# A change to a kernel

A Trainium2 kernel in Tile for eight cores. Each change is traced through the code before it is run; then its result is given, and at the end why.

## The inputs

From the reference program:

~~~python
kernel_name = 'mk_conv_preact_d1_conv_nchw64_r2_bae7de'
_drawn_inputs = setup_float32
def setup_float32(seed: int=0):
    np.random.seed(seed)
    _w = jnp.asarray
    def _rec_inputs():
        import jax
        import jax.numpy as jnp
        _gk = jax.random.key(0)
        x = -9.26e-05 + 0.9999 * jax.random.normal(jax.random.fold_in(_gk, 1), (16, 32, 96, 96), jnp.float32)
        return x
    x = _rec_inputs()
    def _L0_conv_setup():
        import jax, jax.numpy as jnp
        import numpy as np
        NUM_FEAT = 32
        N_EXPERTS = 7
        RES_SCALE = 1.0
        def _conv2d_same(x_nchw, w_oihw, b):
            y = jax.lax.conv_general_dilated(x_nchw, w_oihw, window_strides=(1, 1), padding='SAME', dimension_numbers=('NCHW', 'OIHW', 'NCHW'))
            return y + b[None, :, None, None]
        key = jax.random.key(0)
        ks = jax.random.split(key, 12)
        B, C, H, W = (16, NUM_FEAT, 96, 96)
        s = 0.05
        inp = {'x': jax.random.normal(ks[0], (B, C, H, W), jnp.float32), 'conv1_w': jax.random.normal(ks[1], (C, C, 3, 3), jnp.float32) * s, 'conv1_b': jax.random.normal(ks[2], (C,), jnp.float32) * s, 'conv2_w': jax.random.normal(ks[3], (C, C, 3, 3), jnp.float32) * s, 'conv2_b': jax.random.normal(ks[4], (C,), jnp.float32) * s, 'experts_w1': jax.random.normal(ks[5], (N_EXPERTS, C, C, 3, 3), jnp.float32) * s, 'experts_b1': jax.random.normal(ks[6], (N_EXPERTS, C), jnp.float32) * s, 'experts_w2': jax.random.normal(ks[7], (N_EXPERTS, C, C, 3, 3), jnp.float32) * s, 'experts_b2': jax.random.normal(ks[8], (N_EXPERTS, C), jnp.float32) * s, 'gate_w': jax.random.normal(ks[9], (N_EXPERTS, C), jnp.float32) * (1.0 / np.sqrt(C)), 'gate_b': jax.random.normal(ks[10], (N_EXPERTS,), jnp.float32) * 0.01}
        return inp
    _L0_conv_all = _L0_conv_setup()
    _L0_conv_in = {k: v for k, v in _L0_conv_all.items() if k in ('conv1_w', 'conv1_b', 'conv2_w', 'conv2_b', 'experts_w1', 'experts_b1', 'experts_w2', 'experts_b2', 'gate_w', 'gate_b')}
    del _L0_conv_all
    return {'x': x, 'L0_conv_conv1_w': _L0_conv_in['conv1_w'], 'L0_conv_conv1_b': _L0_conv_in['conv1_b'], 'L0_conv_conv2_w': _L0_conv_in['conv2_w'], 'L0_conv_conv2_b': _L0_conv_in['conv2_b'], 'L0_conv_experts_w1': _L0_conv_in['experts_w1'], 'L0_conv_experts_b1': _L0_conv_in['experts_b1'], 'L0_conv_experts_w2': _L0_conv_in['experts_w2'], 'L0_conv_experts_b2': _L0_conv_in['experts_b2'], 'L0_conv_gate_w': _L0_conv_in['gate_w'], 'L0_conv_gate_b': _L0_conv_in['gate_b']}
def setup_float32(seed=0):
    import zlib
    import numpy as np
    out = dict(_drawn_inputs(seed))
    spreads = {}
    factors = {'L0_conv_conv1_b': 3.598,
     'L0_conv_experts_b1': 8.0,
     'L0_conv_experts_b2': 5.905,
     'L0_conv_gate_w': 64.0,
     'L0_conv_gate_b': 36.976}
    for name, (base, spread) in spreads.items():
        noise = np.random.default_rng([zlib.crc32(name.encode()), seed]).standard_normal(out[name].shape)
        drawn = base * np.exp(spread * noise) if base else spread * noise
        out[name] = jnp.asarray(drawn.astype(out[name].dtype))
    for name, factor in factors.items():
        out[name] = (out[name] * factor).astype(out[name].dtype)
    return out
def setup_inputs():
    return {k: jnp.asarray(v).astype(jnp.bfloat16) for k, v in setup_float32(0).items()}
~~~

## The kernel

This version passes the check below.

~~~python
import numpy as np
from concourse import mybir
from concourse.libnrt import PhysicalAddress, get_dma_mask_from_physical, logical_to_physical_core_id
F32 = mybir.dt.float32
BF = mybir.dt.bfloat16
ACT = mybir.ActivationFunctionType
ALU = mybir.AluOpType
ET = mybir.EngineType
C, H, W = 32, 96, 96
HW = H * W
CHUNKS = ([4, 4, 8, 8], [8, 8, 4, 4])
WP, C0 = 100, 2
FRAC = 1728 / 9216
T0 = 2
def input_shard_spec():
    return {"x": (("core_a", "core_b", "hbm"), None, None, None)}
def kernel(tc, ins, outs):
    nc = tc.nc
    x, out = ins["x"], outs[0]
    p = lambda k: ins["L0_conv_" + k]
    sel_np = (np.arange(128)[:, None] % 32 == np.arange(128)[None, :] % 32).astype(np.float32) * FRAC
    mk_np = np.zeros((128, 24), np.float32)
    for q in range(128):
        mk_np[q, q // 32] = 1.0 / FRAC
        mk_np[q, 8 + 4 + q // 32] = 1.0 / FRAC
        if q < 8:
            mk_np[q, 16 + q] = 1.0
    consts_dram = nc.inline_tensor(np.concatenate([sel_np, mk_np], axis=1).astype(np.float32), name="selconst")
    import contextlib
    with contextlib.ExitStack() as es:
        cp = es.enter_context(tc.sbuf_pool(name="cp", bufs=1))
        ps1p = es.enter_context(tc.psum_pool(name="ps1p", bufs=4))
        ps2p = es.enter_context(tc.psum_pool(name="ps2p", bufs=1))
        psm = es.enter_context(tc.psum_pool(name="psm", bufs=1))
        order = [(s, k) for s in range(2) for k in range(len(CHUNKS[s]))]
        slots = {}
        for s, k in order:
            slots[s, k] = cp.tile([128, 8, CHUNKS[s][k] * W], BF, name=f"slot{s}_{k}")
        cc = es.enter_context(
            tc.collective(
                replica_groups=[list(range(8))], shared_outs=[slots[o][:] for o in order], sems=len(order)
            )
        )
        manual = contextlib.ExitStack()
        manual.enter_context(tc.manual_schedule())
        S = [cp.tile([128, 24 * W], BF, name=f"S{s}") for s in range(2)]
        X4 = [cp.tile([128, 51, WP], BF, name=f"X4_{s}") for s in range(2)]
        Y4 = [cp.tile([128, 51, W], BF, name=f"Y4_{s}") for s in range(2)]
        def chunk_view(dram, s, k):
            r = CHUNKS[s][k]
            row0 = 4 * sum(CHUNKS[s][:k])
            return dram[:, row0 : row0 + 4 * r, :].rearrange("c (i r) w -> i c (r w)", i=4)
        def foff(s, k):
            return sum(CHUNKS[s][:k]) * W
        def load_S(s, k, eng):
            r = CHUNKS[s][k]
            eng.dma_start(out=S[s][:, foff(s, k) : foff(s, k) + r * W], in_=chunk_view(x[s], s, k))
        def load_X(s, lo, hi, eng):
            v = x[s].rearrange("c (t j) w -> j c t w", j=2)
            for j in range(2):
                eng.dma_start(
                    out=X4[s][32 * j : 32 * j + 32, lo + T0 : hi + T0, C0 : C0 + W], in_=v[j, :, lo:hi, :]
                )
        def zero_pads(s):
            nc.vector.memset(X4[s][:, :, C0 - 1 : C0 + W + 1 : W + 1], 0.0)
            nc.vector.memset(X4[s][0:64, 0:2, C0 : C0 + W], 0.0)
            nc.vector.memset(X4[s][0:64, 50:51, C0 : C0 + W], 0.0)
            nc.vector.memset(X4[s][64:128, 0:1, C0 : C0 + W], 0.0)
            nc.vector.memset(X4[s][64:128, 49:51, C0 : C0 + W], 0.0)
        wraw = [cp.tile([128, 2, 288], BF, name=f"wraw{ci}") for ci in (1, 2)]
        we = [p(f"experts_w{ci}").rearrange("e o i h w -> (e o) (i h w)") for ci in (1, 2)]
        wb = [p(f"conv{ci}_w").rearrange("o i h w -> o (i h w)") for ci in (1, 2)]
        gb = cp.tile([128, 7], BF, name="gb")
        cst = cp.tile([128, 152], F32, name="cst")
        sel = cst[:, 0:128]
        bt = cp.tile([8, 2, 32], BF, name="bt")
        load_S(0, 0, nc.sync)
        load_S(0, 1, nc.scalar)
        nc.scalar.dma_start(out=gb[:], in_=p("gate_b")[:].rearrange("(o e) -> o e", o=1).broadcast_to([128, 7]))
        load_S(0, 2, nc.sync)
        load_S(0, 3, nc.sync)
        nc.sync.dma_start(out=wraw[0][:, 0, :], in_=we[0][0:128, :])
        nc.sync.dma_start(out=wraw[0][0:96, 1, :], in_=we[0][128:224, :])
        load_X(0, 0, 10, nc.sync)
        load_X(0, 10, 18, nc.sync)
        load_X(0, 18, 34, nc.sync)
        load_X(0, 34, 48, nc.sync)
        for k in range(len(CHUNKS[1])):
            load_S(1, k, nc.sync)
        load_X(1, 0, 18, nc.sync)
        load_X(1, 18, 34, nc.sync)
        load_X(1, 34, 48, nc.sync)
        nc.gpsimd.dma_start(out=cst[:], in_=consts_dram[:])
        nc.gpsimd.dma_start(out=wraw[0][96:128, 1, :], in_=wb[0])
        dum = cp.tile([128, 1], F32, name="dum")
        epst = cp.tile([128, 1], F32, name="epst")
        zw = cp.tile([128, 640], BF, name="zw")
        nc.vector.memset(dum[:], 1.0)
        nc.vector.memset(epst[:], 1e-5)
        nc.vector.memset(zw[:], 0.0)
        nc.scalar.activation(dum[:], dum[:], ACT.Exp)
        zero_pads(0)
        zero_pads(1)
        for s in range(2):
            nc.vector.memset(Y4[s][0:64, T0 - 1 : T0, :], 0.0)
            nc.vector.memset(Y4[s][64:128, T0 + 47 : T0 + 48, :], 0.0)
        warm_ps = ps2p.tile([128, 2, 512], F32, name="ps2")
        def warm(n):
            for _ in range(n):
                nc.tensor.matmul(warm_ps[:, 0, :], lhsT=zw[:, 512:640], rhs=zw[:, 0:512], start=True, stop=True)
        warm(10)
        nmax = cp.tile([128, 1], F32, name="nmax")
        ex = cp.tile([128, 8], F32, name="ex")
        esum = cp.tile([128, 1], F32, name="esum")
        rs = cp.tile([128, 1], F32, name="rs")
        gp = cp.tile([128, 3], F32, name="gp")
        gpx = cp.tile([128, 3, 8], F32, name="gpx")
        GRb = [cp.tile([128, 32], BF, name=f"GRb{k}") for k in range(2)]
        btf = cp.tile([8, 2, 4, 32], F32, name="btf")
        ST = [dict() for _ in range(2)]
        DV = [(0, 384), (768, 384), (1152, 384), (1536, 288), (1824, 288)]
        AC = [(384, 384), (2112, 192)]
        def stats_dve(s, b):
            if "st" not in ST[s]:
                ST[s]["st"] = cp.tile([128, len(DV), 6], F32, name=f"st{s}")
            o, n = DV[b]
            nc.vector.bn_stats(out=ST[s]["st"][:, b, :], in_=S[s][:, o : o + n])
        def stats_act(s, b):
            if "ac" not in ST[s]:
                ST[s]["ac"] = cp.tile([128, 2, 2], F32, name=f"ac{s}")
                ST[s]["junk"] = cp.tile([128, 384], BF, name=f"junk{s}")
            ac, junk = ST[s]["ac"], ST[s]["junk"]
            o, n = AC[b]
            sc = 1.0 / (HW * FRAC)
            nc.scalar.activation(junk[:, 0:n], S[s][:, o : o + n], ACT.Copy, scale=sc, accum_out=ac[:, b, 0:1])
            nc.scalar.activation(
                junk[:, 0:n], S[s][:, o : o + n], ACT.Square, scale=float(np.sqrt(sc)), accum_out=ac[:, b, 1:2]
            )
        def stats_comb(s):
            mv = cp.tile([128, 2], F32, name=f"mv{s}")
            nc.vector.bn_aggr(out=mv[:], in_=ST[s]["st"][:].rearrange("p a b -> p (a b)"))
            nc.vector.scalar_tensor_tensor(
                out=mv[:, 1:2], in0=mv[:, 0:1], scalar=mv[:, 0:1], in1=mv[:, 1:2], op0=ALU.mult, op1=ALU.add
            )
            ST[s]["mv"] = mv
        def stats_mm(s):
            ac, mv = ST[s]["ac"], ST[s]["mv"]
            sps = psm.tile([128, 512], F32, name="bps")
            for i, rhs in enumerate((ac[:, 0, :], ac[:, 1, :], mv[:])):
                nc.tensor.matmul(sps[:, 0:2], lhsT=sel, rhs=rhs, start=(i == 0), stop=(i == 2))
            ST[s]["sps"] = sps
        def stats_var(s):
            sps = ST[s]["sps"]
            ms = cp.tile([128, 2], F32, name=f"ms{s}")
            var = cp.tile([128, 1], F32, name=f"var{s}")
            nc.vector.tensor_copy(ms[:], sps[:, 0:2])
            nc.vector.tensor_scalar(out=var[:], in0=ms[:, 0:1], scalar1=ms[:, 0:1], scalar2=None, op0=ALU.mult)
            nc.vector.tensor_scalar(
                out=var[:], in0=var[:], scalar1=ms[:, 1:2], scalar2=0.0, op0=ALU.subtract, op1=ALU.min
            )
            nc.scalar.activation(var[:], var[:], ACT.Sqrt, bias=epst[:], scale=-1.0)
            ST[s].update(ms=ms, var=var)
        def stats_r(s):
            r = cp.tile([128, 1], F32, name=f"r{s}")
            nc.vector.reciprocal(r[:], ST[s]["var"][:])
            ST[s]["r"] = r
        def pads(s):
            m = ST[s]["ms"]
            for pa, pb, a, b in ((0, 64, 0, 2), (64, 128, 0, 1), (0, 64, 50, 51), (64, 128, 49, 51)):
                v = X4[s][pa:pb, a:b, C0 : C0 + W]
                nc.vector.tensor_scalar(out=v, in0=v, scalar1=m[pa:pb, 0:1], scalar2=None, op0=ALU.add)
            v = X4[s][:, :, C0 - 1 : C0 + W + 1 : W + 1]
            nc.vector.tensor_scalar(out=v, in0=v, scalar1=m[:, 0:1], scalar2=None, op0=ALU.add)
        def mean_split(s):
            mh = cp.tile([128, 2], BF, name=f"mh{s}")
            m = ST[s]["ms"][:, 0:1]
            nc.vector.tensor_scalar(out=mh[:, 0:1], in0=m, scalar1=-1.0, scalar2=None, op0=ALU.mult)
            nc.vector.scalar_tensor_tensor(
                out=mh[:, 1:2], in0=m, scalar=-1.0, in1=mh[:, 0:1], op0=ALU.mult, op1=ALU.subtract
            )
            ST[s]["mh"] = mh
        def copy_half(s, lo, hi):
            nc.vector.tensor_copy(
                X4[s][64:128, lo + T0 - 1 : hi + T0 - 1, C0 : C0 + W], X4[s][0:64, lo + T0 : hi + T0, C0 : C0 + W]
            )
        wps = psm.tile([128, 512], F32, name="wps")
        def mix(ci):
            wv = wraw[ci][:].rearrange("p k (i a) -> p k a i", a=9)
            wacc = wps[:, 192 * ci : 192 * ci + 192].rearrange("p (d j o) -> p d j o", d=3, j=2)
            for g, j in ((3, 0), (0, 1)):
                nc.tensor.matmul(
                    wacc[32 * g : 32 * g + 32, :, j, :], lhsT=zw[:, 0:32], rhs=zw[:, 0:96], start=True, stop=True
                )
            for step in range(12):
                for g in range(4):
                    steps = [(j, d, k) for j in range(2) if 0 <= g - j <= 2 for d in range(3) for k in range(2)]
                    if step >= len(steps):
                        continue
                    j, d, k = steps[step]
                    nc.tensor.matmul(
                        wacc[32 * g : 32 * g + 32, d, j, :], lhsT=wv[:, k, (g - j) * 3 + d, :], rhs=GRb[k][:],
                        start=(k == 0), stop=(k == 1),
                    )
        W1 = [cp.tile([128, 3, 2, 32], BF, name=f"W1_{s}") for s in range(2)]
        W2 = cp.tile([128, 3, 2, 32], BF, name="W2")
        kb = [cp.tile([128, 1], F32, name=f"kb{ci}") for ci in range(2)]
        def scale_w1(s):
            nc.vector.tensor_scalar(
                out=W1[s][:].rearrange("p a b c -> p (a b c)"), in0=wps[:, 0:192], scalar1=ST[s]["r"][:],
                scalar2=None, op0=ALU.mult,
            )
        def kbias(ci):
            bps = psm.tile([128, 512], F32, name="bps")
            nc.tensor.matmul(
                bps[:, 0:1], lhsT=btf[:, ci].rearrange("p a b -> p (a b)"), rhs=gp[0:8, 2:3], start=True, stop=True
            )
            nc.vector.tensor_copy(kb[ci][:], bps[:, 0:1])
        O = {o: slots[o][:, 0, :] for o in order}
        XR = [cp.tile([128, 24 * W], BF, name=f"XR{s}") for s in range(2)]
        def bias1_mm(s):
            mh = ST[s]["mh"]
            ps = psm.tile([128, 512], F32, name="bps")
            for di in range(3):
                for h in range(2):
                    for g in range(4):
                        nc.tensor.matmul(
                            ps[32 * g : 32 * g + 32, 0:1], lhsT=W1[s][:, di, 0, :], rhs=mh[:, h : h + 1],
                            start=(di == 0 and h == 0), stop=(di == 2 and h == 1), skip_group_check=True,
                        )
            ST[s]["bps"] = ps
        def bias1(s):
            b1 = cp.tile([128, 1], F32, name=f"b1_{s}")
            nc.vector.tensor_tensor(out=b1[:], in0=ST[s]["bps"][:, 0:1], in1=kb[0][:], op=ALU.add)
            ST[s]["b1"] = b1
        def residual_coef(s):
            r, ms = ST[s]["r"], ST[s]["ms"]
            r1 = cp.tile([128, 1], F32, name=f"r1_{s}")
            be = cp.tile([128, 1], F32, name=f"be_{s}")
            nc.vector.tensor_scalar(out=r1[:], in0=r[:], scalar1=1.0, scalar2=None, op0=ALU.add)
            nc.vector.scalar_tensor_tensor(
                out=be[:], in0=ms[:, 0:1], scalar=r[:], in1=kb[1][:], op0=ALU.mult, op1=ALU.subtract
            )
            ST[s].update(r1=r1, be=be)
        def residual(s, a, b):
            nc.vector.tensor_scalar(
                out=XR[s][:, a:b], in0=S[s][:, a:b], scalar1=ST[s]["r1"][:], scalar2=ST[s]["be"][:], op0=ALU.mult,
                op1=ALU.subtract,
            )
        G1 = [(1, -1), (0, 0), (1, 0), (0, 1)]
        DX = [(1, slice(0, 96), slice(0, 96)), (0, slice(1, 96), slice(0, 95)), (2, slice(0, 95), slice(1, 96))]
        def conv1_mm(s, t, n):
            ps = ps1p.tile([128, 512], F32, name="ps1")
            acc = ps[:, 0 : n * W].rearrange("p (n w) -> p n w", w=W)
            for d in range(3):
                for g, (j, sh) in enumerate(G1):
                    a = t + sh + T0
                    nc.tensor.matmul(
                        acc[32 * g : 32 * g + 32], lhsT=W1[s][:, d, j, :],
                        rhs=X4[s][:, a : a + n, C0 - 1 + d : C0 - 1 + d + W],
                        start=(d == 0), stop=(d == 2), skip_group_check=True,
                    )
            return ps
        def evac1(s, ps, t, n, eng, pa=0, pb=128, skip=0):
            n -= skip
            dst = Y4[s][pa:pb, t + skip + T0 : t + skip + n + T0, :].rearrange("p n w -> p (n w)")
            src = ps[pa:pb, skip * W : (skip + n) * W]
            b1 = ST[s]["b1"][pa:pb, :]
            if eng is nc.scalar:
                nc.scalar.activation(dst, src, ACT.Relu, bias=b1)
            else:
                nc.vector.tensor_scalar(out=dst, in0=src, scalar1=b1, scalar2=0.0, op0=ALU.add, op1=ALU.max)
        def piece(s, t):
            ps = conv1_mm(s, t, 4)
            if t == 44:
                evac1(s, ps, t, 4, nc.scalar, 0, 64)
                evac1(s, ps, t, 3, nc.vector, 64, 128)
            else:
                evac1(s, ps, t, 4, nc.scalar)
        def head(s):
            a = conv1_mm(s, -1, 5)
            return a
        def head_evac(s, a):
            evac1(s, a, -1, 5, nc.scalar, 64, 128)
            evac1(s, a, -1, 5, nc.vector, 0, 64, skip=1)
        def conv2_mm(s, k):
            r = CHUNKS[s][k]
            n = r // 2
            tb = 2 * sum(CHUNKS[s][:k])
            ps = ps2p.tile([128, 2, 512], F32, name="ps2")
            for par, (j, sh) in enumerate([(1, -1), (0, 0)]):
                acc = ps[:, par, 0 : n * W].rearrange("p (n w) -> p n w", w=W)
                for di, (d, oc, ic) in enumerate(DX):
                    for i in range(4):
                        a = tb + i * n + sh + T0
                        nc.tensor.matmul(
                            acc[32 * i : 32 * i + 32, :, oc],
                            lhsT=W2[:, d, j, :],
                            rhs=Y4[s][:, a : a + n, ic],
                            start=(di == 0),
                            stop=(di == 2),
                            skip_group_check=True,
                        )
            return ps
        def conv2_add(s, k, ps):
            r = CHUNKS[s][k]
            n = r // 2
            o = foff(s, k)
            nc.vector.tensor_tensor(
                out=O[s, k].rearrange("p (n b w) -> p n b w", b=2, w=W),
                in0=ps[:, :, 0 : n * W].rearrange("p b (n w) -> p n b w", w=W),
                in1=XR[s][:, o : o + r * W].rearrange("p (n b w) -> p n b w", b=2, w=W),
                op=ALU.add,
            )
        stats_dve(0, 0)
        stats_dve(0, 1)
        nc.vector.tensor_reduce(out=nmax[:], in_=gb[:], axis=mybir.AxisListType.X, op=ALU.max, negate=True)
        nc.scalar.activation(ex[:, 0:7], gb[:], ACT.Exp, bias=nmax[:], accum_out=esum[:])
        nc.gpsimd.tensor_copy(ex[:, 7:8], esum[:])
        stats_act(0, 0)
        stats_act(0, 1)
        nc.scalar.activation(dum[:], dum[:], ACT.Sqrt)
        stats_dve(0, 2)
        nc.vector.reciprocal(rs[:], esum[:])
        for k in range(3):
            nc.gpsimd.tensor_tensor(
                out=gpx[:, k, :], in0=ex[:], in1=cst[:, 128 + 8 * k : 136 + 8 * k], op=ALU.mult
            )
        stats_dve(0, 3)
        stats_dve(0, 4)
        stats_comb(0)
        nc.vector.tensor_reduce(out=gp[:], in_=gpx[:], axis=mybir.AxisListType.X, op=ALU.add)
        nc.vector.tensor_scalar(out=gp[:], in0=gp[:], scalar1=rs[:], scalar2=None, op0=ALU.mult)
        for k in range(2):
            nc.vector.tensor_scalar(
                out=GRb[k][:], in0=cst[:, 0:32], scalar1=gp[:, k : k + 1], scalar2=None, op0=ALU.mult
            )
        nc.gpsimd.dma_start(out=wraw[1][:, 0, :], in_=we[1][0:128, :])
        nc.gpsimd.dma_start(out=wraw[1][0:96, 1, :], in_=we[1][128:224, :])
        nc.gpsimd.dma_start(out=wraw[1][96:128, 1, :], in_=wb[1])
        for ci in (1, 2):
            nc.gpsimd.dma_start(out=bt[0:7, ci - 1, :], in_=p(f"experts_b{ci}")[:, :])
            nc.gpsimd.dma_start(out=bt[7:8, ci - 1, :], in_=p(f"conv{ci}_b").rearrange("(u o) -> u o", u=1))
        for g in range(4):
            nc.gpsimd.tensor_copy(btf[:, :, g, :], bt[:])
        stats_mm(0)
        warm(2)
        mix(0)
        warm(2)
        stats_var(0)
        mean_split(0)
        copy_half(0, 0, 10)
        stats_r(0)
        scale_w1(0)
        pads(0)
        kbias(0)
        bias1_mm(0)
        h0 = head(0)
        bias1(0)
        head_evac(0, h0)
        p4 = conv1_mm(0, 4, 4)
        evac1(0, p4, 4, 4, nc.vector)
        mix(1)
        nc.scalar.activation(W2[:].rearrange("p a b c -> p (a b c)"), wps[:, 192:384], ACT.Copy)
        kbias(1)
        copy_half(0, 10, 18)
        piece(0, 8)
        residual_coef(0)
        residual(0, 0, 768)
        ps = conv2_mm(0, 0)
        conv2_add(0, 0, ps)
        copy_half(0, 18, 34)
        piece(0, 12)
        piece(0, 16)
        residual(0, 768, 2304)
        ps = conv2_mm(0, 1)
        conv2_add(0, 1, ps)
        copy_half(0, 34, 48)
        stats_dve(1, 0)
        piece(0, 20)
        stats_act(1, 0)
        stats_dve(1, 1)
        piece(0, 24)
        stats_act(1, 1)
        stats_dve(1, 2)
        piece(0, 28)
        stats_dve(1, 3)
        stats_dve(1, 4)
        piece(0, 32)
        stats_comb(1)
        ps = conv2_mm(0, 2)
        stats_mm(1)
        conv2_add(0, 2, ps)
        stats_var(1)
        copy_half(1, 0, 18)
        piece(0, 36)
        mean_split(1)
        stats_r(1)
        scale_w1(1)
        pads(1)
        piece(0, 40)
        piece(0, 44)
        copy_half(1, 18, 34)
        residual_coef(1)
        bias1_mm(1)
        h1 = head(1)
        bias1(1)
        head_evac(1, h1)
        ps = conv2_mm(0, 3)
        conv2_add(0, 3, ps)
        piece(1, 4)
        residual(1, 0, 2304)
        copy_half(1, 34, 48)
        piece(1, 8)
        piece(1, 12)
        piece(1, 16)
        ps = conv2_mm(1, 0)
        conv2_add(1, 0, ps)
        piece(1, 20)
        piece(1, 24)
        piece(1, 28)
        piece(1, 32)
        ps = conv2_mm(1, 1)
        conv2_add(1, 1, ps)
        piece(1, 36)
        piece(1, 40)
        ps = conv2_mm(1, 2)
        conv2_add(1, 2, ps)
        piece(1, 44)
        ps = conv2_mm(1, 3)
        conv2_add(1, 3, ps)
        manual.close()
        for arm in tc.SwitchCoreId([ET.Pool, ET.SP]):
            rank = arm.logical % 8
            base = arm.logical - rank
            phys = lambda rr: logical_to_physical_core_id(base + rr, arm.node_id_4)
            if rank == 0:
                inc = sum(bin(get_dma_mask_from_physical(phys(rr), phys(0))).count("1") for rr in range(1, 8))
                cc.wait_entry_barrier(synchronizes=[slots[order[0]][:, 1:8, :]])
                for n, (s, k) in enumerate(order):
                    nc.sync.dma_start(out=chunk_view(out[s], s, k), in_=O[s, k])
                    cc.wait_inc(cc.sems[n], inc, acquire=[slots[s, k][:, 1:8, :]])
                    r = CHUNKS[s][k]
                    row0 = 4 * sum(CHUNKS[s][:k])
                    ov = out.rearrange("(q v) c h w -> v c q (h w)", v=2)[s]
                    for i in range(4):
                        f0 = (row0 + i * r) * W
                        nc.sync.dma_start(
                            out=ov[:, 1:8, f0 : f0 + r * W], in_=slots[s, k][32 * i : 32 * i + 32, 1:8, :]
                        )
            else:
                dst = PhysicalAddress.from_phys(phys(0) % 128)
                mask = get_dma_mask_from_physical(phys(rank), phys(0))
                for n, (s, k) in enumerate(order):
                    cc.remote_dma(
                        slots[s, k][:, rank, :], O[s, k], remote_sem=cc.sems[n], pid=dst.pnc, routing_id=dst.rid,
                        dma_engine_mask=mask,
                    )
~~~

## The check

Each version is built for the chip and then run in the instruction-level simulator with its race detector on. The run must end, and the outputs must be finite and agree with the reference within bounds. A version can fail by a data race, a semaphore race, a deadlock, NaN or inf, wrong values, a read of memory that it has not written, or a refusal by the build. The simulator fills memory that was never written with NaN and refuses most reads of bytes that still belong to an earlier tile. Tile gives a tile its slot at its first write; tiles of one tag take their slots in the order in which the code first writes them, while other ready work may be reordered; a deadlock over slots is found when the kernel is built.

## Change 1, to the kernel above

~~~diff
--- before.py
+++ after.py
@@ -8,9 +8,9 @@
 ET = mybir.EngineType
 C, H, W = 32, 96, 96
 HW = H * W
-CHUNKS = ([4, 4, 8, 8], [8, 8, 4, 4])
+CHUNKS = ([4] * 6, [4] * 6)
 WP, C0 = 100, 2
-FRAC = 1728 / 9216
+FRAC = 1 / 4
 T0 = 2
 def input_shard_spec():
     return {"x": (("core_a", "core_b", "hbm"), None, None, None)}
@@ -30,7 +30,7 @@
     with contextlib.ExitStack() as es:
         cp = es.enter_context(tc.sbuf_pool(name="cp", bufs=1))
         ps1p = es.enter_context(tc.psum_pool(name="ps1p", bufs=4))
-        ps2p = es.enter_context(tc.psum_pool(name="ps2p", bufs=1))
+        ps2p = es.enter_context(tc.psum_pool(name="ps2p", bufs=2))
         psm = es.enter_context(tc.psum_pool(name="psm", bufs=1))
         order = [(s, k) for s in range(2) for k in range(len(CHUNKS[s]))]
         slots = {}
@@ -74,11 +74,8 @@
         cst = cp.tile([128, 152], F32, name="cst")
         sel = cst[:, 0:128]
         bt = cp.tile([8, 2, 32], BF, name="bt")
-        load_S(0, 0, nc.sync)
-        load_S(0, 1, nc.scalar)
-        nc.scalar.dma_start(out=gb[:], in_=p("gate_b")[:].rearrange("(o e) -> o e", o=1).broadcast_to([128, 7]))
-        load_S(0, 2, nc.sync)
-        load_S(0, 3, nc.sync)
+        for k in range(len(CHUNKS[0])):
+            load_S(0, k, nc.sync)
         nc.sync.dma_start(out=wraw[0][:, 0, :], in_=we[0][0:128, :])
         nc.sync.dma_start(out=wraw[0][0:96, 1, :], in_=we[0][128:224, :])
         load_X(0, 0, 10, nc.sync)
@@ -90,8 +87,14 @@
         load_X(1, 0, 18, nc.sync)
         load_X(1, 18, 34, nc.sync)
         load_X(1, 34, 48, nc.sync)
+        def load_b(ci):
+            nc.gpsimd.dma_start(out=bt[0:7, ci - 1, :], in_=p(f"experts_b{ci}")[:, :])
+            nc.gpsimd.dma_start(out=bt[7:8, ci - 1, :], in_=p(f"conv{ci}_b").rearrange("(u o) -> u o", u=1))
+        nc.gpsimd.dma_start(out=gb[:], in_=p("gate_b")[:].rearrange("(o e) -> o e", o=1).broadcast_to([128, 7]))
         nc.gpsimd.dma_start(out=cst[:], in_=consts_dram[:])
         nc.gpsimd.dma_start(out=wraw[0][96:128, 1, :], in_=wb[0])
+        load_b(1)
+        load_b(2)
         dum = cp.tile([128, 1], F32, name="dum")
         epst = cp.tile([128, 1], F32, name="epst")
         zw = cp.tile([128, 640], BF, name="zw")
@@ -104,11 +107,11 @@
         for s in range(2):
             nc.vector.memset(Y4[s][0:64, T0 - 1 : T0, :], 0.0)
             nc.vector.memset(Y4[s][64:128, T0 + 47 : T0 + 48, :], 0.0)
-        warm_ps = ps2p.tile([128, 2, 512], F32, name="ps2")
+        warm_ps = ps2p.tile([128, 2, 256], F32, name="ps2")
         def warm(n):
             for _ in range(n):
-                nc.tensor.matmul(warm_ps[:, 0, :], lhsT=zw[:, 512:640], rhs=zw[:, 0:512], start=True, stop=True)
-        warm(10)
+                nc.tensor.matmul(warm_ps[:].rearrange("p a b -> p (a b)"), lhsT=zw[:, 512:640], rhs=zw[:, 0:512], start=True, stop=True)
+        warm(12)
         nmax = cp.tile([128, 1], F32, name="nmax")
         ex = cp.tile([128, 8], F32, name="ex")
         esum = cp.tile([128, 1], F32, name="esum")
@@ -118,24 +121,10 @@
         GRb = [cp.tile([128, 32], BF, name=f"GRb{k}") for k in range(2)]
         btf = cp.tile([8, 2, 4, 32], F32, name="btf")
         ST = [dict() for _ in range(2)]
-        DV = [(0, 384), (768, 384), (1152, 384), (1536, 288), (1824, 288)]
-        AC = [(384, 384), (2112, 192)]
         def stats_dve(s, b):
             if "st" not in ST[s]:
-                ST[s]["st"] = cp.tile([128, len(DV), 6], F32, name=f"st{s}")
-            o, n = DV[b]
-            nc.vector.bn_stats(out=ST[s]["st"][:, b, :], in_=S[s][:, o : o + n])
-        def stats_act(s, b):
-            if "ac" not in ST[s]:
-                ST[s]["ac"] = cp.tile([128, 2, 2], F32, name=f"ac{s}")
-                ST[s]["junk"] = cp.tile([128, 384], BF, name=f"junk{s}")
-            ac, junk = ST[s]["ac"], ST[s]["junk"]
-            o, n = AC[b]
-            sc = 1.0 / (HW * FRAC)
-            nc.scalar.activation(junk[:, 0:n], S[s][:, o : o + n], ACT.Copy, scale=sc, accum_out=ac[:, b, 0:1])
-            nc.scalar.activation(
-                junk[:, 0:n], S[s][:, o : o + n], ACT.Square, scale=float(np.sqrt(sc)), accum_out=ac[:, b, 1:2]
-            )
+                ST[s]["st"] = cp.tile([128, 6, 6], F32, name=f"st{s}")
+            nc.vector.bn_stats(out=ST[s]["st"][:, b, :], in_=S[s][:, 384 * b : 384 * b + 384])
         def stats_comb(s):
             mv = cp.tile([128, 2], F32, name=f"mv{s}")
             nc.vector.bn_aggr(out=mv[:], in_=ST[s]["st"][:].rearrange("p a b -> p (a b)"))
@@ -144,21 +133,19 @@
             )
             ST[s]["mv"] = mv
         def stats_mm(s):
-            ac, mv = ST[s]["ac"], ST[s]["mv"]
             sps = psm.tile([128, 512], F32, name="bps")
-            for i, rhs in enumerate((ac[:, 0, :], ac[:, 1, :], mv[:])):
-                nc.tensor.matmul(sps[:, 0:2], lhsT=sel, rhs=rhs, start=(i == 0), stop=(i == 2))
+            nc.tensor.matmul(sps[:, 0:2], lhsT=sel, rhs=ST[s]["mv"][:], start=True, stop=True)
             ST[s]["sps"] = sps
         def stats_var(s):
             sps = ST[s]["sps"]
-            ms = cp.tile([128, 2], F32, name=f"ms{s}")
+            ms = cp.tile([128, 1], F32, name=f"ms{s}")
             var = cp.tile([128, 1], F32, name=f"var{s}")
-            nc.vector.tensor_copy(ms[:], sps[:, 0:2])
-            nc.vector.tensor_scalar(out=var[:], in0=ms[:, 0:1], scalar1=ms[:, 0:1], scalar2=None, op0=ALU.mult)
+            nc.vector.tensor_scalar(out=var[:], in0=sps[:, 0:1], scalar1=sps[:, 0:1], scalar2=None, op0=ALU.mult)
+            nc.vector.tensor_copy(ms[:], sps[:, 0:1])
             nc.vector.tensor_scalar(
-                out=var[:], in0=var[:], scalar1=ms[:, 1:2], scalar2=0.0, op0=ALU.subtract, op1=ALU.min
-            )
-            nc.scalar.activation(var[:], var[:], ACT.Sqrt, bias=epst[:], scale=-1.0)
+                out=var[:], in0=sps[:, 1:2], scalar1=var[:], scalar2=0.0, op0=ALU.subtract, op1=ALU.max
+            )
+            nc.scalar.activation(var[:], var[:], ACT.Sqrt, bias=epst[:])
             ST[s].update(ms=ms, var=var)
         def stats_r(s):
             r = cp.tile([128, 1], F32, name=f"r{s}")
@@ -276,17 +263,16 @@
                 evac1(s, ps, t, 3, nc.vector, 64, 128)
             else:
                 evac1(s, ps, t, 4, nc.scalar)
-        def head(s):
-            a = conv1_mm(s, -1, 5)
-            return a
-        def head_evac(s, a):
-            evac1(s, a, -1, 5, nc.scalar, 64, 128)
-            evac1(s, a, -1, 5, nc.vector, 0, 64, skip=1)
+        def head_mm(s):
+            return conv1_mm(s, 0, 4), conv1_mm(s, -1, 1)
+        def head_evac(s, ps):
+            evac1(s, ps[0], 0, 4, nc.scalar)
+            evac1(s, ps[1], -1, 1, nc.vector, 64, 128)
         def conv2_mm(s, k):
             r = CHUNKS[s][k]
             n = r // 2
             tb = 2 * sum(CHUNKS[s][:k])
-            ps = ps2p.tile([128, 2, 512], F32, name="ps2")
+            ps = ps2p.tile([128, 2, 256], F32, name="ps2")
             for par, (j, sh) in enumerate([(1, -1), (0, 0)]):
                 acc = ps[:, par, 0 : n * W].rearrange("p (n w) -> p n w", w=W)
                 for di, (d, oc, ic) in enumerate(DX):
@@ -311,40 +297,35 @@
                 in1=XR[s][:, o : o + r * W].rearrange("p (n b w) -> p n b w", b=2, w=W),
                 op=ALU.add,
             )
-        stats_dve(0, 0)
-        stats_dve(0, 1)
+        for b in range(3):
+            stats_dve(0, b)
         nc.vector.tensor_reduce(out=nmax[:], in_=gb[:], axis=mybir.AxisListType.X, op=ALU.max, negate=True)
         nc.scalar.activation(ex[:, 0:7], gb[:], ACT.Exp, bias=nmax[:], accum_out=esum[:])
+        nc.scalar.activation(dum[:], dum[:], ACT.Sqrt)
         nc.gpsimd.tensor_copy(ex[:, 7:8], esum[:])
-        stats_act(0, 0)
-        stats_act(0, 1)
-        nc.scalar.activation(dum[:], dum[:], ACT.Sqrt)
-        stats_dve(0, 2)
-        nc.vector.reciprocal(rs[:], esum[:])
         for k in range(3):
             nc.gpsimd.tensor_tensor(
                 out=gpx[:, k, :], in0=ex[:], in1=cst[:, 128 + 8 * k : 136 + 8 * k], op=ALU.mult
             )
+        nc.gpsimd.dma_start(out=wraw[1][:, 0, :], in_=we[1][0:128, :])
+        nc.gpsimd.dma_start(out=wraw[1][0:96, 1, :], in_=we[1][128:224, :])
+        nc.gpsimd.dma_start(out=wraw[1][96:128, 1, :], in_=wb[1])
+        for g in range(4):
+            nc.gpsimd.tensor_copy(btf[:, :, g, :], bt[:])
         stats_dve(0, 3)
         stats_dve(0, 4)
+        nc.vector.reciprocal(rs[:], esum[:])
+        nc.vector.tensor_reduce(out=gp[:], in_=gpx[:], axis=mybir.AxisListType.X, op=ALU.add)
+        stats_dve(0, 5)
+        nc.vector.tensor_scalar(out=gp[:], in0=gp[:], scalar1=rs[:], scalar2=None, op0=ALU.mult)
         stats_comb(0)
-        nc.vector.tensor_reduce(out=gp[:], in_=gpx[:], axis=mybir.AxisListType.X, op=ALU.add)
-        nc.vector.tensor_scalar(out=gp[:], in0=gp[:], scalar1=rs[:], scalar2=None, op0=ALU.mult)
         for k in range(2):
             nc.vector.tensor_scalar(
                 out=GRb[k][:], in0=cst[:, 0:32], scalar1=gp[:, k : k + 1], scalar2=None, op0=ALU.mult
             )
-        nc.gpsimd.dma_start(out=wraw[1][:, 0, :], in_=we[1][0:128, :])
-        nc.gpsimd.dma_start(out=wraw[1][0:96, 1, :], in_=we[1][128:224, :])
-        nc.gpsimd.dma_start(out=wraw[1][96:128, 1, :], in_=wb[1])
-        for ci in (1, 2):
-            nc.gpsimd.dma_start(out=bt[0:7, ci - 1, :], in_=p(f"experts_b{ci}")[:, :])
-            nc.gpsimd.dma_start(out=bt[7:8, ci - 1, :], in_=p(f"conv{ci}_b").rearrange("(u o) -> u o", u=1))
-        for g in range(4):
-            nc.gpsimd.tensor_copy(btf[:, :, g, :], bt[:])
         stats_mm(0)
-        warm(2)
         mix(0)
+        kbias(0)
         warm(2)
         stats_var(0)
         mean_split(0)
@@ -352,9 +333,8 @@
         stats_r(0)
         scale_w1(0)
         pads(0)
-        kbias(0)
         bias1_mm(0)
-        h0 = head(0)
+        h0 = head_mm(0)
         bias1(0)
         head_evac(0, h0)
         p4 = conv1_mm(0, 4, 4)
@@ -365,69 +345,57 @@
         copy_half(0, 10, 18)
         piece(0, 8)
         residual_coef(0)
-        residual(0, 0, 768)
-        ps = conv2_mm(0, 0)
-        conv2_add(0, 0, ps)
+        residual(0, 0, 384)
+        both = lambda s, k: conv2_add(s, k, conv2_mm(s, k))
+        both(0, 0)
         copy_half(0, 18, 34)
         piece(0, 12)
+        residual(0, 384, 2304)
         piece(0, 16)
-        residual(0, 768, 2304)
-        ps = conv2_mm(0, 1)
-        conv2_add(0, 1, ps)
+        both(0, 1)
         copy_half(0, 34, 48)
+        piece(0, 20)
         stats_dve(1, 0)
-        piece(0, 20)
-        stats_act(1, 0)
         stats_dve(1, 1)
         piece(0, 24)
-        stats_act(1, 1)
+        both(0, 2)
         stats_dve(1, 2)
+        stats_dve(1, 3)
         piece(0, 28)
-        stats_dve(1, 3)
         stats_dve(1, 4)
+        stats_dve(1, 5)
         piece(0, 32)
+        both(0, 3)
         stats_comb(1)
-        ps = conv2_mm(0, 2)
-        stats_mm(1)
-        conv2_add(0, 2, ps)
-        stats_var(1)
         copy_half(1, 0, 18)
         piece(0, 36)
+        stats_mm(1)
+        stats_var(1)
         mean_split(1)
+        piece(0, 40)
         stats_r(1)
         scale_w1(1)
         pads(1)
-        piece(0, 40)
+        both(0, 4)
+        residual_coef(1)
         piece(0, 44)
         copy_half(1, 18, 34)
-        residual_coef(1)
         bias1_mm(1)
-        h1 = head(1)
+        h1 = head_mm(1)
         bias1(1)
         head_evac(1, h1)
-        ps = conv2_mm(0, 3)
-        conv2_add(0, 3, ps)
+        both(0, 5)
+        residual(1, 0, 2304)
         piece(1, 4)
-        residual(1, 0, 2304)
         copy_half(1, 34, 48)
         piece(1, 8)
-        piece(1, 12)
-        piece(1, 16)
-        ps = conv2_mm(1, 0)
-        conv2_add(1, 0, ps)
-        piece(1, 20)
-        piece(1, 24)
-        piece(1, 28)
-        piece(1, 32)
-        ps = conv2_mm(1, 1)
-        conv2_add(1, 1, ps)
-        piece(1, 36)
-        piece(1, 40)
-        ps = conv2_mm(1, 2)
-        conv2_add(1, 2, ps)
+        both(1, 0)
+        for k in range(1, 5):
+            piece(1, 8 * k + 4)
+            piece(1, 8 * k + 8)
+            both(1, k)
         piece(1, 44)
-        ps = conv2_mm(1, 3)
-        conv2_add(1, 3, ps)
+        both(1, 5)
         manual.close()
         for arm in tc.SwitchCoreId([ET.Pool, ET.SP]):
             rank = arm.logical % 8
@@ -437,7 +405,9 @@
                 inc = sum(bin(get_dma_mask_from_physical(phys(rr), phys(0))).count("1") for rr in range(1, 8))
                 cc.wait_entry_barrier(synchronizes=[slots[order[0]][:, 1:8, :]])
                 for n, (s, k) in enumerate(order):
-                    nc.sync.dma_start(out=chunk_view(out[s], s, k), in_=O[s, k])
+                    first = 1 if n == 0 else 0
+                    if first:
+                        nc.sync.dma_start(out=chunk_view(out[s], s, k), in_=O[s, k])
                     cc.wait_inc(cc.sems[n], inc, acquire=[slots[s, k][:, 1:8, :]])
                     r = CHUNKS[s][k]
                     row0 = 4 * sum(CHUNKS[s][:k])
@@ -445,7 +415,7 @@
                     for i in range(4):
                         f0 = (row0 + i * r) * W
                         nc.sync.dma_start(
-                            out=ov[:, 1:8, f0 : f0 + r * W], in_=slots[s, k][32 * i : 32 * i + 32, 1:8, :]
+                            out=ov[:, first:8, f0 : f0 + r * W], in_=slots[s, k][32 * i : 32 * i + 32, first:8, :]
                         )
             else:
                 dst = PhysicalAddress.from_phys(phys(0) % 128)
~~~

### Trace

1. The diff, in order.
 - `CHUNKS` becomes six chunks of 4 per sample, and `FRAC` becomes 1/4.
 - `ps2p` goes from `bufs=1` to `bufs=2`.
 - Sample 0's S loads become a loop on sync. `gb` and the bias loads move to the gpsimd queue at the start.
 - `warm_ps` and the conv2 tile become `[128, 2, 256]`, tag `ps2`.
 - ScalarE statistics are dropped. `st` becomes `[128, 6, 6]`, and `stats_mm` makes one matmul into tag `bps`.
 - `stats_var` reads PSUM directly, and `ms` shrinks to one column.
 - The head is split into two `ps1` tiles.
 - The gate, `btf` and `wraw[1]` work is reordered. `kbias(0)` moves to just after `mix(0)`, ahead of `stats_var(0)`.
 - The piece, conv2 and residual order is reworked for six chunks.
 - Rank 0's stores take columns `first:8`.

2. Chunk arithmetic. With r=4, `foff` is 0, 384, ..., 1920, and the last chunk ends at 2304 = 24·96. `row0` is 0, 16, ..., 80, and 80+16 = 96. `bn_stats` block b reads 384b to 384b+384, so b=0 reads 0..384, b=3 reads 1152..1536 and b=5 reads 1920..2304. Each block matches one load and all six are written. The totals of S and of the slots are unchanged, and `len(order)` is 12 semaphores against the 256 on the core, of which some are reserved.

3. Does the new `FRAC` keep the means and gates right? Each partition aggregates 2304 of 9216 elements, and `sel` sums the four partitions of a channel times 1/4, which is the mean. `GRb` is `cst[:, 0:32]` (1/4) times `gp`, which carries `1.0 / FRAC` = 4, so the product is one gate. After `stats_comb`, column 1 is var+mean², so `sps[:, 1:2]` is E[x²]. Then `subtract` of mean² with `max` 0, and `Sqrt` with `epst`, give the deviation. The values agree. A PSUM `in0` with a PSUM pointer scalar is legal: the Trainium skill's PSUM page allows one PSUM tensor input and says that pointer scalars do not count.

4. PSUM space. `ps1` has 4 banks, `ps2` 2 slots of 2·256·4 = 2048 bytes (2 banks), and `bps` and `wps` one each, so 8 in all. That fits exactly.

5. Can the two parities in one bank destroy each other? For par 0 the columns are 0..192, and for par 1 they are 256..448. Each quadrant's par 0 group runs di=0, 1, 2 before par 1 starts. The start of par 1 clears the bits of the whole bank in that quadrant, but not the data, as the PSUM page states. Par 0 is complete by then and never adds again. `conv2_add` reads after both. This closes.

6. Row coverage. `conv2_mm(0, 0)` reads Y4 rows -1..7; `head_mm` gives 0..3 and row -1 for partitions 64:128, the memset supplies row -1 for 0:64, and `p4` gives 4..7. A middle trip, `both(0, 2)`, needs rows 15..23, and `piece(0, 20)` precedes it. In the sample 1 loop, k=1 issues pieces 12 and 16 and needs 7..15; k=4 issues 36 and 40 and needs 31..39. `both(1, 5)` needs 39..47, after `piece(1, 44)`. `residual(0, 384, 2304)` stands before `both(0, 1)`, which reads XR from 384. All are written earlier.

7. Early loads. `load_b` writes all 8 rows of `bt` (0:7 and 7:8) before the `btf` copies, and `gb` is written before the `nmax` reduction. The `gpx` products need `cst`, loaded above. DMA-to-compute order comes from tracked dependencies.

8. Now the `bps` tag, in a pool with `bufs=1`. Its tiles in code order begin: `sps` of `stats_mm(0)`, then the tile in `kbias(0)`, then that of `bias1_mm(0)`. The new lines read `stats_mm(0)`, `mix(0)`, `kbias(0)`, `warm(2)`, `stats_var(0)`. Is `sps` still live when `kbias(0)` first writes its tile? Yes: `stats_var(0)` still has to execute `in0=sps[:, 0:1]`, `tensor_copy(ms[:], sps[:, 0:1])` and `in0=sps[:, 1:2]`. There is one slot, so the `kbias(0)` matmul into `bps[:, 0:1]` must wait until all three VectorE reads have finished.

9. Can those reads run first? They sit on VectorE after the last line of `kbias(0)`, `nc.vector.tensor_copy(kb[ci][:], bps[:, 0:1])`. That copy needs the `kbias(0)` matmul. Everything lies inside `tc.manual_schedule()`, entered before these lines and closed by `manual.close()` after `conv2_add` of the last chunk, which by its name keeps the written order per engine. The ScalarE and VectorE queues are strict FIFO, as the PSUM page says, so once the copy stands ahead, the reads stay behind it.
 - PE: `kbias(0)` matmul waits for the release of `sps`.
 - The release of `sps` waits for the three reads in `stats_var(0)`.
 - VectorE: those reads wait behind the `kb[0]` copy.
 - The `kb[0]` copy waits for the `kbias(0)` matmul.
 This is a cycle. Before the change `stats_var(0)` preceded `kbias(0)`, so the slot was free.

10. Other uses of the tag. `bias1_mm(0)` is read by `bias1(0)` before `kbias(1)`; `kbias(1)` copies before `stats_mm(1)`; `stats_var(1)` precedes `bias1_mm(1)`. These close. For `ps2`, `warm_ps` holds one slot until the `warm(2)` before `stats_var(0)`, conv2 uses start later, and `both` adds directly after its matmuls. The two head tiles fit in four `ps1` slots.

11. Rank 0 stores. For n=0 column 0 goes out by its own DMA and `first`=1; for n=1..11 columns 0:8 go together. `q=0` of `ov` is `out[s]`, and column 0 is O, written by VectorE and tracked. Destination and source both have 32×8×384 elements for n=1..11, and 32×7×384 for n=0. This closes.

12. Weighing. The arithmetic, banks, rows and stores hold. The `bps` cycle does not depend on timing, only on the written order being kept; were the scheduler free to hoist `stats_var(0)` above the `kb[0]` copy, the cycle would vanish, and that is the remaining doubt. The forecast is a deadlock over the single `bps` slot, found at build.

Verdict before the run: it deadlocks (chance of passing: 10 in 100).

### Result

The version deadlocked.

~~~text
concourse.bass_interp.DeadlockException: Deadlock detected!
Tile bps_289 (needed by I-290, InstMatmult from kernel.py::201) is waiting for a slot of tag 'bps' (without tag= or offset=, a tile's tag is its name) of pool 'psm' (bufs=1); all of that tag's slots are held by bps_249.
If the tiles on a line above must be live at the same time, raise bufs= for their tag or give some of them another tag.
Core 0, ins I-291, InstTensorCopy from kernel.py::204 deadlocked waiting for instruction I-290, InstMatmult from kernel.py::201 to complete in instruction I-291
Core 0, ins I-292, InstMatmult from kernel.py::113 deadlocked waiting for instruction I-290, InstMatmult from kernel.py::201 to start in instruction I-292
Core 0, ins I-293, InstMatmult from kernel.py::113 deadlocked waiting for instruction I-292, InstMatmult from kernel.py::113 to start in instruction I-293
Core 0, ins I-296, InstTensorScalarPtr from kernel.py::143 deadlocked waiting for instruction I-291, InstTensorCopy from kernel.py::204 to start in instruction I-296
Core 0, ins I-297, InstTensorCopy from kernel.py::144 deadlocked waiting for instruction I-296, InstTensorScalarPtr from kernel.py::143 to start in instruction I-297
Core 0, ins I-298, InstTensorScalarPtr from kernel.py::145 deadlocked waiting for instruction I-296, InstTensorScalarPtr from kernel.py::143 to complete in instruction I-298
Core 0, ins I-298, InstTensorScalarPtr from kernel.py::145 deadlocked waiting for instruction I-297, InstTensorCopy from kernel.py::144 to start in instruction I-298
Core 0, ins I-299, InstActivation from kernel.py::148 deadlocked waiting for instruction I-298, InstTensorScalarPtr from kernel.py::145 to complete in instruction I-299
Core 0, ins I-301, InstTensorScalarPtr from kernel.py::164 deadlocked waiting for instruction I-297, InstTensorCopy from kernel.py::144 to complete in instruction I-301
Core 0, ins I-301, InstTensorScalarPtr from kernel.py::164 deadlocked
~~~

## Why change 1 failed

Another version passed the same check. Against the failing version:

~~~diff
--- before.py
+++ after.py
@@ -196,12 +196,13 @@
                 out=W1[s][:].rearrange("p a b c -> p (a b c)"), in0=wps[:, 0:192], scalar1=ST[s]["r"][:],
                 scalar2=None, op0=ALU.mult,
             )
-        def kbias(ci):
-            bps = psm.tile([128, 512], F32, name="bps")
+        def kbias_mm(ci):
             nc.tensor.matmul(
-                bps[:, 0:1], lhsT=btf[:, ci].rearrange("p a b -> p (a b)"), rhs=gp[0:8, 2:3], start=True, stop=True
-            )
-            nc.vector.tensor_copy(kb[ci][:], bps[:, 0:1])
+                wps[:, 400 + ci : 401 + ci], lhsT=btf[:, ci].rearrange("p a b -> p (a b)"), rhs=gp[0:8, 2:3],
+                start=True, stop=True,
+            )
+        def kbias_cp(ci):
+            nc.vector.tensor_copy(kb[ci][:], wps[:, 400 + ci : 401 + ci])
         O = {o: slots[o][:, 0, :] for o in order}
         XR = [cp.tile([128, 24 * W], BF, name=f"XR{s}") for s in range(2)]
         def bias1_mm(s):
@@ -325,13 +326,14 @@
             )
         stats_mm(0)
         mix(0)
-        kbias(0)
+        kbias_mm(0)
         warm(2)
         stats_var(0)
         mean_split(0)
         copy_half(0, 0, 10)
         stats_r(0)
         scale_w1(0)
+        kbias_cp(0)
         pads(0)
         bias1_mm(0)
         h0 = head_mm(0)
@@ -341,7 +343,8 @@
         evac1(0, p4, 4, 4, nc.vector)
         mix(1)
         nc.scalar.activation(W2[:].rearrange("p a b c -> p (a b c)"), wps[:, 192:384], ACT.Copy)
-        kbias(1)
+        kbias_mm(1)
+        kbias_cp(1)
         copy_half(0, 10, 18)
         piece(0, 8)
         residual_coef(0)
~~~

`psm` is opened with `bufs=1`, so the tag `bps` has one slot. In the failing order `stats_mm(0)` writes its `bps` tile first, and `mix(0)` then `kbias(0)` follow, ahead of `stats_var(0)`. The message shows `bps_289`, needed by matmul I-290, waiting while `bps_249` holds the only slot; line 201 is the matmul of `kbias`, and the only `bps` tile written before `kbias(0)` is that of `stats_mm(0)`, so `bps_249` is that tile.

That slot is released only after the reads of `sps` in `stats_var(0)`. Those reads, I-296 to I-298, stand behind the `kb` copy I-291 in the written order: I-291 waits for I-290 to complete, I-296 waits for I-291 to start, and I-290 waits for the slot that the reads still hold. The rule comes from the message (one slot, held) together with the order kept inside `tc.manual_schedule()`.

In the kernel before the change, `stats_var(0)` preceded `kbias(0)`, so the slot had been read out.

The repair cures it: `kbias_mm` writes `wps[:, 400 + ci : 401 + ci]`, a tile already in its own slot, so no `bps` slot is requested there. Columns 400 and 401 lie past the mix columns 0 to 383. `kbias_cp(0)` is a separate call after `scale_w1(0)`, so the copy no longer precedes the reads of `sps`.

On a chip. The build stops while the instructions are being ordered, so no program exists and nothing reaches a chip.

The trace in hindsight. The forecast was right. Steps 8 and 9 decided it: the single `bps` slot, the three VectorE reads of `sps` still to come, and the `kb[0]` copy ahead of them. The printed chain has the same links, I-290, I-291 and I-296 to I-298. Step 9 took the kept order from the name `tc.manual_schedule()`; the lines saying that I-296 waits for I-291 to start confirm it, and settle the doubt left in step 12 about hoisting. The values, rows and stores that other steps closed were not run in this version, since the build stopped.

To carry over. When a call that first writes a tile of a `bufs=1` tag is moved under a manual schedule, check that every read of the previous tile of that tag stands before anything that waits on the new tile on the same engine.
